# A change to a kernel

A Trainium2 kernel in Tile. Each change is traced through the code before it is run; then its result is given, and at the end why.

## The inputs

The reference program's inputs, by name, type and shape:

~~~text
x: float32 [2, 1024, 256]
cond_2048: float32 [2, 512]
cond_1024: float32 [2, 256]
mask_BxS_ik0: int32 [2, 1024]
mask_BxS_ff1: float32 [2, 1024]
L0_cond_ln_g: float32 [256]
L0_cond_ln_b: float32 [256]
L0_cond_ada_w: float32 [768, 512]
L0_cond_ada_b: float32 [768]
L0_cond_in_proj_w: float32 [1024, 256]
L0_cond_conv_w: float32 [512, 4]
L0_cond_conv_b: float32 [512]
L0_cond_x_proj_w: float32 [96, 512]
L0_cond_dt_proj_w: float32 [512, 64]
L0_cond_dt_proj_b: float32 [512]
L0_cond_A_log: float32 [512, 16]
L0_cond_D_param: float32 [512]
L0_cond_out_proj_w: float32 [256, 512]
L1_cond_norm1_g: float32 [256]
L1_cond_norm1_b: float32 [256]
L1_cond_norm2_g: float32 [256]
L1_cond_norm2_b: float32 [256]
L1_cond_Wx: float32 [512, 256]
L1_cond_bx: float32 [512]
L1_cond_Wz: float32 [512, 256]
L1_cond_bz: float32 [512]
L1_cond_Wf: float32 [256, 512]
L1_cond_bf: float32 [256]
L1_cond_Wada: float32 [768, 512]
L1_cond_bada: float32 [768]
L1_cond_Wc1: float32 [512, 512]
L1_cond_bc1: float32 [512]
L1_cond_Wc2: float32 [512, 512]
L1_cond_bc2: float32 [512]
L1_cond_Wdbc1: float32 [96, 512]
L1_cond_Wdt1: float32 [512, 64]
L1_cond_bdt1: float32 [512]
L1_cond_Alog1: float32 [512, 16]
L1_cond_Dp1: float32 [512]
L1_cond_Wdbc2: float32 [96, 512]
L1_cond_Wdt2: float32 [512, 64]
L1_cond_bdt2: float32 [512]
L1_cond_Alog2: float32 [512, 16]
L1_cond_Dp2: float32 [512]
L2_cond_norm_scale: float32 [256]
L2_cond_norm_bias: float32 [256]
L2_cond_Wq: float32 [256, 256]
L2_cond_bq: float32 [256]
L2_cond_Wk: float32 [256, 256]
L2_cond_bk: float32 [256]
L2_cond_Wv: float32 [256, 256]
L2_cond_bv: float32 [256]
L2_cond_film_emb_W: float32 [512, 512]
L2_cond_film_emb_b: float32 [512]
L2_cond_film_norm_scale: float32 [256]
L2_cond_film_norm_bias: float32 [256]
L2_cond_film_out_W: float32 [256, 256]
L2_cond_film_out_b: float32 [256]
L3_cond_norm_w: float32 [256]
L3_cond_norm_b: float32 [256]
L3_cond_q_w: float32 [256, 256]
L3_cond_q_b: float32 [256]
L3_cond_k_w: float32 [256, 256]
L3_cond_k_b: float32 [256]
L3_cond_v_w: float32 [256, 256]
L3_cond_v_b: float32 [256]
L3_cond_emb_w: float32 [512, 512]
L3_cond_emb_b: float32 [512]
L3_cond_sb_norm_w: float32 [256]
L3_cond_sb_norm_b: float32 [256]
L3_cond_out_w: float32 [256, 256]
L3_cond_out_b: float32 [256]
~~~

## The kernel

This version passes the check below. Parts that the changes do not touch are left out, as marked.

~~~python
from contextlib import ExitStack
import concourse.bass as bass
import concourse.tile as tile
from concourse import mybir
from concourse._compat import with_exitstack
from concourse.bass import ts
from concourse.bass_utils import run_bass_kernel_spmd
from concourse.masks import make_identity
F32 = mybir.dt.float32
I32 = mybir.dt.int32
AF = mybir.ActivationFunctionType
ALU = mybir.AluOpType
AX = mybir.AxisListType
B, T, D, DI, N, R = 2, 1024, 256, 512, 16, 64
H, DH = 16, 16
P = 128
NT = T // P
NS, DS = 4, 32
# ... lines 19 to 24 stand in the diff
    ("ln_g0", 2), ("ln_b0", 2), ("ada_b0", 4), ("conv_w", 16), ("conv_b", 4),
    ("dt_b0", 4), ("D0", 4), ("Alog0", 64),
    ("n2g", 2), ("n2b", 2), ("bx", 4), ("bz", 4), ("bc1", 4), ("bc2", 4),
    ("dt_b1", 4), ("dt_b2", 4), ("D1", 4), ("D2", 4), ("Alog1", 64), ("Alog2", 64),
    ("ng2", 2), ("nb2", 2), ("bk2", 2), ("emb_b2", 4), ("fg2", 2), ("fb2", 2),
    ("ng3", 2), ("nb3", 2), ("bq3", 4), ("bk3", 4), ("emb_b3", 4), ("fg3", 2), ("fb3", 2),
    ("mask3", 16),
):
    _COLS[_name] = (_NCOLS, _n)
    _NCOLS += _n
_ROWS = {n: i for i, n in enumerate(("bf1", "bq2", "bv2", "bo2", "bv3", "bo3"))}
@with_exitstack
def kernel_body(ctx: ExitStack, tc: tile.TileContext, a: dict, out: bass.AP):
    nc = tc.nc
# ... lines 39 to 45 stand in the diff
    home = [act]
    def abuf(shape=(P, T), dtype=F32):
        return home[0].tile(list(shape), dtype, tag="act", name="act_t")
    wides = []
    def wide(tag="wide"):
        bufs = {"dA": 2, "ys": 1, "wide": 3}[tag]
        return wides[-1].tile([P, T], F32, tag=tag, name=f"{tag}_t", bufs=bufs)
    def bank():
        return psC.tile([P, 512], F32, tag="bank", name="bank_t")
    def hb():
# ... lines 56 to 61 stand in the diff
    nc.sync.dma_start(cT, a["condT"])
    mcol_i = const.tile([P, B * NT], I32, tag="mcol_i", name="mcol_i")
    nc.sync.dma_start(mcol_i, a["mask_i_cols"])
    ident = const.tile([P, P], F32, tag="ident", name="ident")
    make_identity(nc, ident)
    ones = const.tile([1, P], F32, tag="ones", name="ones")
    nc.gpsimd.memset(ones, 1.0)
    eps = const.tile([P, 1], F32, tag="eps", name="eps")
    nc.gpsimd.memset(eps, EPS)
    one = const.tile([P, 1], F32, tag="one", name="one")
    nc.gpsimd.memset(one, 1.0)
# ... lines 73 to 86 left out
    fold = const.tile([P, DS], F32, tag="fold", name="fold")
    nc.vector.tensor_reduce(fold, ident.rearrange("p (c n) -> p c n", n=NS), AX.X, ALU.add)
    keep = const.tile([P, B * NT], F32, tag="keep", name="keep")
    nc.vector.tensor_scalar(keep, mcol_i, 1.0, None, ALU.not_equal)
    def col(name, i=0, n=1):
        at, size = _COLS[name]
        assert i + n <= size
        return cols[:, at + i : at + i + n]
    def row(name):
        t = small.tile([1, D], F32, tag="row", name="row", bufs=1)
# ... lines 97 to 99 left out
    for i in range(3):
        t = const.tile([P, 64], F32, tag=f"negA{i}", name=f"negA{i}")
        nc.scalar.activation(t, col(f"Alog{i}", 0, 64), AF.Exp)
        nc.vector.tensor_scalar_mul(t, t, -1.0)
        negA.append(t)
    sc = const.tile([P, 4, B], F32, tag="sc", name="sc")
    nc.scalar.activation(sc, cT, AF.Silu)
    def small_t(shape, tag, bufs=2):
        return small.tile(list(shape), F32, tag=tag, name=tag, bufs=bufs)
    def load_k(name, width):
# ... lines 110 to 116 stand in the diff
        o = const.tile([P, n, B], F32, tag=f"cc_{bias}", name=f"cc_{bias}")
# ... lines 118 to 124 stand in the diff
        nc.vector.tensor_tensor(
            o, ps[:, : n * B].rearrange("p (c b) -> p c b", b=B),
            col(bias, 0, n).unsqueeze(2).to_broadcast([P, n, B]), ALU.add,
        )
        return o
    def cond_rows(w, scb, brow, at, b, name):
# ... lines 131 to 140 stand in the diff
        s = const.tile([P, 2, B], F32, tag=f"{name}s", name=f"{name}s")
        o = const.tile([P, 2, B], F32, tag=f"{name}o", name=f"{name}o")
        for c in range(2):
            nc.vector.tensor_scalar(
                s[:, c, :], mod[:, scale_at + c, :], 1.0, None, ALU.add
            )
            nc.vector.scalar_tensor_tensor(
                o[:, c, :], s[:, c, :], col(bias, c), mod[:, shift_at + c, :], ALU.mult, ALU.add
            )
            nc.vector.tensor_scalar(s[:, c, :], s[:, c, :], col(g, c), None, ALU.mult)
        return s, o
    def spread_cond():
        scb = abuf((P, 4, B, P))
        nc.vector.tensor_copy(scb, sc.unsqueeze(3).to_broadcast([P, 4, B, P]))
# ... lines 155 to 166 stand in the diff
        nc.sync.dma_start(brow, a["ada_row1"])
        w = load_k("ada_w1", 3 * D)
        g1 = abuf((P, 2, D))
        nc.sync.dma_start(g1[:, 0, :], a["norm1_g"].partition_broadcast(P))
        nc.sync.dma_start(g1[:, 1, :], a["norm1_b"].partition_broadcast(P))
        yield
        for b in range(B):
            o = cond_rows(w, scb, brow, 0, b, f"shift1_{b}")
            yield
            s = cond_rows(w, scb, brow, D, b, f"scale1_{b}")
            yield
            cond["gate1"].append(cond_rows(w, scb, brow, 2 * D, b, f"gate1_{b}"))
            t = small_t((P, D), "t")
            nc.gpsimd.tensor_scalar(s, s, 1.0, None, ALU.add)
            nc.gpsimd.tensor_tensor(t, s, g1[:, 1, :], ALU.mult)
            nc.gpsimd.tensor_tensor(o, o, t, ALU.add)
            nc.gpsimd.tensor_tensor(s, s, g1[:, 0, :], ALU.mult)
            cond["s1"].append(s)
            cond["o1"].append(o)
            yield
        for i in (2, 3):
            w = load_k(f"emb_w{i}", 2 * D)
            cond[f"aff{i}"] = affine(
                cond_cols(w, f"emb_b{i}", 4), 0, 2, f"fg{i}", f"fb{i}", f"aff{i}"
            )
            yield
    def weight(name, k, width):
        t = wp.tile([P, k, width], F32, tag=f"w{k * width}", name=f"w_{name}")
        nc.sync.dma_start(t, a[name].rearrange("(k p) m -> p k m", p=P))
        return t
    def weight64(name):
        t = wp.tile([R, DI], F32, tag="dt", name=f"w_{name}")
        nc.sync.dma_start(t, a[name])
        return t
    def positions(src, i):
        return src[ts(i, 512), :].rearrange("(t p) d -> p t d", p=P)
    def pipe(*pairs):
        last = None
        for make, use in pairs:
            if last is not None:
                last[0](last[1])
            last = (use, make())
            yield
        last[0](last[1])
        yield
    def stats(src):
        mv = small_t((P, 4, 2), "mv", 4)
        for j in range(4):
            st = small_t((P, 6), "st", 4)
            nc.vector.bn_stats(st, src[:, j, :])
            nc.vector.bn_aggr(mv[:, j, :], st)
        return mv
    def root(mv):
        r = small_t((P, 4), "rstd", 4)
        nc.scalar.activation(r, mv[:, :, 1], AF.Ln, bias=eps)
        nc.scalar.activation(r, r, AF.Exp, scale=-0.5)
        return r
    def refine(mv, r):
        q = small_t((P, 4), "newt", 4)
        nc.vector.scalar_tensor_tensor(q, mv[:, :, 1], EPS, r, ALU.add, ALU.mult)
        nc.vector.tensor_tensor(q, q, r, ALU.mult)
        nc.vector.tensor_scalar(q, q, -0.5, 1.5, ALU.mult, ALU.add)
        nc.vector.tensor_tensor(r, r, q, ALU.mult)
        nc.vector.scalar_tensor_tensor(q, mv[:, :, 0], -1.0, r, ALU.mult, ALU.mult)
        return q
    def scaled(src, r, q):
        o = abuf((P, 4, D))
        for j in range(4):
            nc.scalar.activation(
                o[:, j, :], src[:, j, :], AF.Identity,
                bias=q[:, j : j + 1], scale=r[:, j : j + 1],
            )
        return o
    def normed(src, res):
        mvs = []
        for t in src:
            mvs.append(stats(t))
            yield
        rs = [root(mv) for mv in mvs]
        yield
        qs = [refine(mv, r) for mv, r in zip(mvs, rs)]
        yield
        for t, r, q in zip(src, rs, qs):
            res.append(scaled(t, r, q))
            yield
    def channels(src, dst, func, scale, bias):
# ... lines 253 to 259 stand in the diff
                dst[c][:, ts(i, 512)], ps, func, bias=bias(c), scale=scale(c)
            )
        return pipe(*(
            (lambda i=i, c=c: turn(i, c), lambda ps, i=i, c=c: take(i, c, ps))
            for i in range(2) for c in range(2)
        ))
    def project(w, wat, src, m, ch):
# ... lines 267 to 304 stand in the diff
    def heads4(w, src):
        pair = [wide() for _ in range(2)]
        for j in range(4):
            r = slice(32 * j, 32 * j + 32)
            nc.tensor.matmul(
                pair[j // 2][:, ts(j % 2, 512)], w(r), src(r), start=True, stop=True
            )
        return pair
    def diag(v, name):
        t = small_t((P, P), name, 1 if name != "dgD" else 2)
        nc.gpsimd.tensor_scalar(t, ident, v, None, ALU.mult)
        return t
    def ssm_inputs(key, u, w_xp, w_dt, dt_b, st):
        dbl = abuf((R + 2 * N, T))
# ... lines 319 to 325 stand in the diff
            return ps
        def take(ch, ps):
            nc.scalar.copy(dbl[:, ts(ch, 512)], ps[: R + 2 * N, :])
        yield from pipe(*(
            (lambda ch=ch: low(ch), lambda ps, ch=ch: take(ch, ps)) for ch in range(2)
        ))
# ... lines 332 to 361 stand in the diff
            nc.sync.dma_start(xt[i], positions(a["x"][b], i))
        w_in = weight("in_w", 2, 2 * DI)
        yield
        o = []
        yield from normed(xt, o)
        xn = [abuf() for _ in range(2)]
        s0, o0 = cond["aff0"]
        yield from channels(
            o, xn, AF.Identity, lambda c: s0[:, c, b : b + 1], lambda c: o0[:, c, b : b + 1]
        )
        w_xp, w_dt = weight("xp_w0", 4, R + 2 * N), weight64("dt_w0")
        u = []
        st["u"] = dbuf((DI, T), f"u0{b}")
# ... lines 375 to 406 stand in the diff
        def one_way(i, st):
            wz = weight(f"c{i}_w", 4, DI)
            w_xp, w_dt = weight(f"xp_w{i}", 4, R + 2 * N), weight64(f"dt_w{i}")
            st["u"] = dbuf((DI, T), f"u{i}{b}")
            z = []
            yield from projected(
                wz, 0, mz, AF.Identity, lambda m: col(f"bc{i}", m), z, True, st["u"]
            )
            yield from ssm_inputs(f"{i}{b}", z, w_xp, w_dt, f"dt_b{i}", st)
        def first():
            xt = [abuf((P, 4, D)) for _ in range(2)]
            for i in range(2):
# ... lines 419 to 425 stand in the diff
                nc.vector.tensor_tensor(v, v, twice(cond["s1"][b], 4), ALU.mult)
                nc.gpsimd.tensor_tensor(v, v, twice(cond["o1"][b], 4), ALU.add)
                yield
            o = []
            yield from normed(skip, o)
            for i, v in enumerate(skip):
                nc.gpsimd.tensor_tensor(v, v, twice(cond["gate1"][b], 4), ALU.mult)
                nc.gpsimd.tensor_tensor(xt[i], xt[i], v, ALU.add)
                nc.sync.dma_start(positions(st1["x"], i), xt[i])
                yield
            xn.extend(abuf() for _ in range(2))
            yield from channels(
                o, xn, AF.Identity, lambda c: col("n2g", c), lambda c: col("n2b", c)
            )
            yield from projected(
                w_xz, DI, xn, AF.Identity, lambda m: col("bz", m), mz
# ... lines 442 to 448 stand in the diff
    def residual(y, w, bias, gate, src, dst):
        def part(v, t2):
            return v[ts(t2, 2 * P), :].rearrange("(t p) d -> p t d", p=P)
        def make(t2):
            xr = small_t((P, 2, D), "xr")
            nc.sync.dma_start(xr, part(src, t2))
            return xr, by_position(w, y, t2, bias)
        def use(t2, v):
            xr, ps = v
            t = small_t((P, 2, D), "t2")
            nc.vector.tensor_tensor(t, ps, twice(gate), ALU.mult)
            nc.gpsimd.tensor_tensor(xr, xr, t, ALU.add)
            nc.sync.dma_start(part(dst, t2), xr)
        return pipe(*(
            (lambda t2=t2: make(t2), lambda v, t2=t2: use(t2, v)) for t2 in range(NT // 2)
        ))
# ... lines 465 to 486 stand in the diff
        def load_bc(self, k):
            for w in range(2):
                t = bcp.tile([P, T], F32, tag="bc", name="bc")
                at = w * N + k * NS
                nc.sync.dma_start(
                    t,
# ... lines 493 to 560 stand in the diff
                nc.vector.tensor_tensor(t, self.ys[d], self.rest[d]["g"], ALU.mult)
                self.res.append(t)
            else:
                if d == 0:
# ... lines 565 to 620 stand in the diff
        for _ in steps:
            pass
    def stylize(b, xb, y, aff, w_o, bias, last):
        s, o = cond[aff]
        hT = [abuf() for _ in range(2)]
        yn = []
        run(normed(y, yn))
        run(channels(
            yn, hT, AF.Silu, lambda c: s[:, c, b : b + 1], lambda c: o[:, c, b : b + 1]
        ))
        for t2 in range(NT // 2):
            ps = by_position(w_o, hT, t2, bias)
            xs = xb[t2 // 2][:, ts(t2 % 2, 2), :]
            nc.vector.tensor_tensor(xs, xs, ps, ALU.add)
# ... lines 635 to 638 left out
    def normed_channels(xb, g, bias):
        xn = [abuf() for _ in range(2)]
        o = []
        run(normed(xb, o))
        run(channels(o, xn, AF.Identity, lambda c: col(g, c), lambda c: col(bias, c)))
        return xn
    def layer2(b, xb, w2):
        xn = normed_channels(xb, "ng2", "nb2")
        mneg_i = abuf((P, T), I32)
        nc.sync.dma_start(mneg_i, a["mask_i"][b].partition_broadcast(P))
        mneg = abuf()
        nc.vector.tensor_scalar(mneg, mneg_i, 1.0, NEG, ALU.is_equal, ALU.mult)
        kp = [abuf((P, 4, D)) for _ in range(2)]
        for c in range(2):
            kT = abuf()
            for ch in range(2):
                nc.vector.scalar_tensor_tensor(
                    kT[:, ts(ch, 512)], project(w2, D, xn, c, ch), col("bk2", c),
                    mneg[:, ts(ch, 512)], ALU.add, ALU.add,
# ... lines 658 to 661 left out
            nc.scalar.activation(kT, kT, AF.Exp, bias=mx, accum_out=sm)
            nc.vector.reciprocal(sm, sm)
            nc.vector.tensor_scalar(kT, kT, sm, None, ALU.mult)
            for i in range(2):
                ps = bank()
                for j in range(4):
                    nc.tensor.transpose(ps[:, ts(j, P)], kT[:, ts(4 * i + j, P)], ident)
                nc.scalar.copy(
# ... lines 670 to 672 left out
        vp = [abuf((P, 4, D)) for _ in range(2)]
        for t2 in range(NT // 2):
            ps = by_position(w2[:, :, 2 * D : 3 * D], xn, t2, r_bv2)
            for i in range(2):
                t = 2 * t2 + i
                nc.vector.tensor_scalar(
                    vp[t // 4][:, t % 4, :], ps[:, i, :],
                    keep[:, b * NT + t : b * NT + t + 1], None, ALU.mult,
                )
        r_bq2 = row("bq2")
        qT = [abuf() for _ in range(2)]
        rq = small.tile([P, NT, H], F32, tag="rq", name="rq")
        for t2 in range(NT // 2):
            ps = by_position(w2[:, :, 0:D], xn, t2, r_bq2)
# ... lines 687 to 691 left out
            nc.vector.tensor_tensor(
                qv, pv, mx.unsqueeze(2).to_broadcast([P, 2 * H, DH]), ALU.subtract
            )
            nc.scalar.activation(q, q, AF.Exp)
            rv = rq[:, ts(t2, 2), :].rearrange("p t h -> p (t h)")
            nc.vector.tensor_reduce(rv, qv, AX.X, ALU.add)
            nc.vector.reciprocal(rv, rv)
            ps = bank()
            for c in range(2):
                for i in range(2):
                    nc.tensor.transpose(ps[:, ts(2 * c + i, P)], q[:, i, ts(c, P)], ident)
            for c in range(2):
                nc.scalar.copy(qT[c][:, ts(t2, 256)], ps[:, ts(c, 256)])
        at = small.tile([P, 2, P], F32, tag="at", name="at")
# ... lines 706 to 730 left out
    def layer3(b, xb, w_qk, w_vo):
        xn = normed_channels(xb, "ng3", "nb3")
# ... lines 733 to 737 left out
        for t2 in range(NT // 2):
# ... lines 739 to 742 left out
            for i in range(2):
                nc.vector.tensor_scalar(
                    v[:, i, :, 0:DH], ps[:, i, :].rearrange("p (h e) -> p h e", e=DH),
                    col("mask3", b * NT + 2 * t2 + i), None, ALU.mult,
                )
            va.append(v)
        ya = []
        for g in range(4):
            qa, ka = abuf(), abuf()
            for ch in range(2):
                nc.scalar.activation(
                    qa[:, ts(ch, 512)], project(w_qk, 0, xn, g, ch), AF.Identity,
                    bias=col("bq3", g),
                )
                ps = bank()
                for k in range(2):
                    nc.tensor.matmul(
                        ps, w_qk[:, k, 512 + g * P : 512 + (g + 1) * P], xn[k][:, ts(ch, 512)],
# ... lines 761 to 763 left out
                nc.scalar.activation(
                    ka[:, ts(ch, 512)], ps, AF.Identity, bias=col("bk3", g)
                )
            mx = abuf((P, NT, P))
# ... lines 768 to 781 left out
            for ch in range(2):
                ps = bank()
                for t in range(4):
                    nc.tensor.transpose(ps[:, ts(t, P)], mx[:, 4 * ch + t, :], ident)
# ... lines 786 to 788 left out
            def scores(step):
                ch, t = divmod(step, NT)
                return heads4(lambda r: ka[r, ts(t, P)], lambda r: qa[r, ts(ch, 512)])
            yg = abuf()
            ahead = scores(0)
            for step in range(2 * NT):
                ch, t = divmod(step, NT)
                if t == 0:
                    av = bank()
                es = [hb() for _ in range(2)]
                for e, ps in zip(es, ahead):
                    nc.scalar.activation(e, ps, AF.Exp)
                if step + 1 < 2 * NT:
                    ahead = scores(step + 1)
                for j in range(4):
                    nc.tensor.matmul(
                        av[32 * j : 32 * j + 32, :],
                        va[t // 2][:, t % 2, 4 * g + j, :], es[j // 2][:, ts(j % 2, 512)],
# ... lines 807 to 810 left out
            ya.append(yg)
        y = [abuf((P, 4, D)) for _ in range(2)]
        for t in range(NT):
            ps = bank()
            for g in range(4):
                nc.tensor.transpose(ps[:, ts(g, P)], ya[g][:, ts(t, P)], ident)
# ... lines 817 to 819 left out
            nc.vector.tensor_tensor(
                y[t // 4][:, t % 4, :].rearrange("p (h e) -> p h e", e=DH),
                pv[:, :, 0:DH], rs.to_broadcast([P, H, DH]), ALU.mult,
            )
        stylize(b, xb, y, "aff3", w_vo[:, :, D:], row("bo3"), True)
    x0 = [dbuf((T, D), f"x0{b}") for b in range(B)]
    x2 = [dbuf((T, D), f"x2{b}") for b in range(B)]
    with ExitStack() as s:
# ... lines 828 to 834 stand in the diff
        s01 = Scan("01", negA[0], "D0", False, True)
        s10 = Scan("10", negA[1], "D1", False, False)
        s20 = Scan("20", negA[2], "D2", True, True, s10)
        s11 = Scan("11", negA[1], "D1", False, False)
        s21 = Scan("21", negA[2], "D2", True, True, s11)
        p00, p01 = layer0(0, s00.st), layer0(1, s01.st)
        p10, p20 = layer1(0, x0[0], s10.st, s20.st)
        p11, p21 = layer1(1, x0[1], s11.st, s21.st)
        later = cond_later()
        def out0(b, y):
            yield from residual(
                y, weight("out_w0", 4, D), None, cond["gate0"][b], a["x"][b], x0[b]
            )
        def out1(b, x1, y):
            yield from residual(
# ... lines 850 to 862 stand in the diff
                lambda: None,
                lambda: behind.add(out1(0, s10.st["x"], s20.res), p21),
                lambda: None,
                lambda: behind.add(out1(1, s11.st["x"], s21.res)),
            ],
        )
        while behind.queue:
            behind.step()
    home[0] = ctx.enter_context(tc.tile_pool(name="act2", bufs=20))
    wides.append(ctx.enter_context(tc.tile_pool(name="psA", bufs=3, space=bass.MemoryType.PSUM)))
    w2 = weight("w2", 2, 4 * D)
    xb = []
    for b in range(B):
        xb.append([abuf((P, 4, D)) for _ in range(2)])
# ... lines 877 to 879 left out
    w_qk = weight("qk_w3", 2, 2 * DI)
    w_vo = weight("vo_w3", 2, 2 * D)
    for b in range(B):
        layer3(b, xb[b], w_qk, w_vo)
def _layout(i):
    import numpy as np
    f = {k: np.asarray(v) for k, v in i.items()}
    def cols(v):
        return v.reshape(-1, P).T
    def cols2(v):
        return v.reshape(-1, P, v.shape[1]).transpose(1, 0, 2).reshape(P, -1)
    def states(v):
        o = v.reshape(DI // DS, DS, NK, NS).transpose(1, 3, 0, 2)
        return o.reshape(P, -1)
    def heads(v, const_at=None):
        o = np.zeros((*v.shape[:-1], H, 32), v.dtype)
        o[..., :DH] = v.reshape(*v.shape[:-1], H, DH)
        if const_at is not None:
            o[..., const_at] = 1.0
        return o.reshape(*v.shape[:-1], H * 32)
    by_name = {
        "ln_g0": cols(f["L0_cond_ln_g"]), "ln_b0": cols(f["L0_cond_ln_b"]),
        "ada_b0": cols(f["L0_cond_ada_b"][: 2 * D]),
        "conv_w": cols2(f["L0_cond_conv_w"]), "conv_b": cols(f["L0_cond_conv_b"]),
# ... lines 904 to 906 left out
        "bx": cols(f["L1_cond_bx"]), "bz": cols(f["L1_cond_bz"]),
# ... lines 908 to 924 left out
    arrays = {
        "x": f["x"],
        "condT": f["cond_2048"].T.reshape(4, P, B).transpose(1, 0, 2),
# ... lines 928 to 932 left out
        "ada_w0": f["L0_cond_ada_w"].T, "ada_row0": f["L0_cond_ada_b"][None, :],
        "ada_w1": f["L1_cond_Wada"].T, "ada_row1": f["L1_cond_bada"][None, :],
        "norm1_g": f["L1_cond_norm1_g"], "norm1_b": f["L1_cond_norm1_b"],
        "emb_w2": f["L2_cond_film_emb_W"], "emb_w3": f["L3_cond_emb_w"],
        "in_w": f["L0_cond_in_proj_w"].T, "xp_w0": f["L0_cond_x_proj_w"].T,
        "dt_w0": f["L0_cond_dt_proj_w"].T, "out_w0": f["L0_cond_out_proj_w"].T,
        "xz_w": np.concatenate([f["L1_cond_Wx"].T, f["L1_cond_Wz"].T], axis=1),
        "c1_w": f["L1_cond_Wc1"].T, "c2_w": f["L1_cond_Wc2"].T,
        "xp_w1": f["L1_cond_Wdbc1"].T, "dt_w1": f["L1_cond_Wdt1"].T,
        "xp_w2": f["L1_cond_Wdbc2"].T, "dt_w2": f["L1_cond_Wdt2"].T,
        "f_w": f["L1_cond_Wf"].T,
# ... lines 944 to 950 left out
def kernel(**inputs):
# ... lines 952 to 963 left out
~~~

## The check

Each version is built for the chip and then run in the instruction-level simulator with its race detector on. The run must end, and the outputs must be finite and agree with the reference within bounds. A version can fail by a data race, a semaphore race, a deadlock, NaN or inf, wrong values, a read of memory that it has not written, or a refusal by the build. The simulator fills memory that was never written with NaN and refuses most reads of bytes that still belong to an earlier tile. Tile gives a tile its slot at its first write; tiles of one tag take their slots in the order in which the code first writes them, while other ready work may be reordered; a deadlock over slots is found when the kernel is built. The race detector takes semaphore waits and drains, with what follows from them, as order. Queue order serves between TensorE's matmuls and transposes, except in the row-tile case below; on another engine it does not order a compute instruction's write after an earlier compute instruction's read, whatever the distance. It also counts as data races, when nothing orders them, two engines on one PSUM bank and 32-partition quadrant, reads included; two matmuls from different row tiles of one tiling mode into one bank and quadrant; and two Pool instructions in which different Q7 cores both read or both write the same 16 partitions, the cores being counted from each operand's start partition. A wait on an engine's compute instruction covers its earlier compute instructions. Most reads of SBUF or PSUM bytes last written under another tensor's name are refused, padding included.

## Change 1, to the kernel above

~~~diff
--- before.py
+++ after.py
@@ -19,6 +19,7 @@
 NK = N // NS
 EPS = 1e-5
 NEG = -1e30
+RATES = (800, 800, 800, 800, 800, 800)
 _COLS = {}
 _NCOLS = 0
 for _name, _n in (
@@ -39,7 +40,7 @@
     const = ctx.enter_context(tc.tile_pool(name="const", bufs=1))
     wp = ctx.enter_context(tc.tile_pool(name="wp", bufs=1))
     act = ctx.enter_context(tc.tile_pool(name="act", bufs=13))
-    hbp = ctx.enter_context(tc.tile_pool(name="hbp", bufs=5))
+    hbp = ctx.enter_context(tc.tile_pool(name="hbp", bufs=6))
     small = ctx.enter_context(tc.tile_pool(name="small", bufs=2))
     dram = ctx.enter_context(tc.tile_pool(name="dram", bufs=1, space=bass.MemoryType.DRAM))
     psC = ctx.enter_context(tc.tile_pool(name="psC", bufs=2, space=bass.MemoryType.PSUM))
@@ -56,6 +57,13 @@
         return hbp.tile([P, T], F32, tag="hb", name="hb_t")
     def dbuf(shape, name):
         return dram.tile(list(shape), F32, tag=name, name=name)
+    work = [0]
+    def mm(o, w, x, **kw):
+        work[0] += x.shape[-1]
+        nc.tensor.matmul(o, w, x, **kw)
+    def flip(o, x):
+        work[0] += P // 2
+        nc.tensor.transpose(o, x, ident)
     cols = const.tile([P, _NCOLS], F32, tag="cols", name="cols")
     nc.sync.dma_start(cols, a["cols"])
     cT = const.tile([P, 4, B], F32, tag="cT", name="cT")
@@ -110,7 +118,7 @@
         tiles = []
         for k in range(4):
             t = abuf((P, width))
-            nc.sync.dma_start(t, a[name][ts(k, P), :])
+            nc.sync.dma_start(t, a[name][ts(k, P), :width])
             tiles.append(t)
         return tiles
     def cond_cols(w, bias, n):
@@ -118,7 +126,7 @@
         ps = bank()
         for c in range(n):
             for k in range(4):
-                nc.tensor.matmul(
+                mm(
                     ps[:, c * B : (c + 1) * B], w[k][:, ts(c, P)], sc[:, k, :],
                     start=(k == 0), stop=(k == 3),
                 )
@@ -131,10 +139,8 @@
         o = const.tile([P, D], F32, tag=name, name=name)
         ps = bank()
         for k in range(4):
-            nc.tensor.matmul(
-                ps[:, :D], scb[:, k, b, :], w[k][:, at : at + D], start=(k == 0), stop=False
-            )
-        nc.tensor.matmul(ps[:, :D], ones, brow[:, at : at + D], start=False, stop=True)
+            mm(ps[:, :D], scb[:, k, b, :], w[k][:, at : at + D], start=(k == 0), stop=False)
+        mm(ps[:, :D], ones, brow[:, at : at + D], start=False, stop=True)
         nc.scalar.copy(o, ps[:, :D])
         return o
     def affine(mod, scale_at, shift_at, g, bias, name):
@@ -155,12 +161,23 @@
         return scb
     cond = {"gate1": [], "s1": [], "o1": []}
     def cond_first():
-        w = load_k("ada_w0", 3 * D)
+        w = load_k("ada_w0", 2 * D)
         cond["aff0"] = affine(cond_cols(w, "ada_b0", 4), 2, 0, "ln_g0", "ln_b0", "aff0")
-        scb = spread_cond()
-        brow = abuf((1, 3 * D))
-        nc.sync.dma_start(brow, a["ada_row0"])
-        cond["gate0"] = [cond_rows(w, scb, brow, 2 * D, b, f"gate0_{b}") for b in range(B)]
+        def gates():
+            scb = spread_cond()
+            brow, w = abuf((1, D)), abuf((P, 4, D))
+            nc.sync.dma_start(brow, a["ada_row0"][:, 2 * D :])
+            nc.sync.dma_start(
+                w, a["ada_w0"][:, 2 * D :].rearrange("(k p) m -> p k m", p=P)
+            )
+            yield
+            cond["gate0"] = []
+            for b in range(B):
+                cond["gate0"].append(
+                    cond_rows([w[:, k, :] for k in range(4)], scb, brow, 0, b, f"gate0_{b}")
+                )
+                yield
+        return gates()
     def cond_later():
         scb = spread_cond()
         brow = abuf((1, 3 * D))
@@ -253,7 +270,7 @@
         def turn(i, c):
             ps = bank()
             for j in range(4):
-                nc.tensor.transpose(ps[:, ts(j, P)], src[i][:, j, ts(c, P)], ident)
+                flip(ps[:, ts(j, P)], src[i][:, j, ts(c, P)])
             return ps
         def take(i, c, ps):
             nc.scalar.activation(
@@ -267,38 +284,53 @@
         ps = bank()
         n = len(src)
         for k in range(n):
-            nc.tensor.matmul(
+            mm(
                 ps, w[:, k, wat + m * P : wat + (m + 1) * P], src[k][:, ts(ch, 512)],
                 start=(k == 0), stop=(k == n - 1),
             )
         return ps
-    def projected(w, wat, src, func, bias, res, keep=True, to=None):
+    def silu(t):
+        nc.scalar.activation(t, t, AF.Silu)
+        nc.scalar.preload_act_table_set("natural_log_exp_and_others")
+    def projected(w, wat, src, func, bias, res, keep=True, to=None, count=None):
         def take(m, ch, ps):
             if ch == 0:
                 res.append(abuf())
             kw = {} if bias is None else {"bias": bias(m)}
-            nc.scalar.activation(res[-1][:, ts(ch, 512)], ps, func, **kw)
-            if ch == 1:
-                if to is not None:
-                    nc.sync.dma_start(to[ts(m, P), :], res[-1])
-                if not keep:
-                    res.pop()
-        return pipe(*(
-            (lambda m=m, ch=ch: project(w, wat, src, m, ch),
-             lambda ps, m=m, ch=ch: take(m, ch, ps))
-            for m in range(4) for ch in range(2)
-        ))
+            nc.scalar.activation(res[-1][:, ts(ch, 512)], ps, AF.Identity, **kw)
+        def leave(m):
+            if func is AF.Silu:
+                silu(res[-1])
+            if to is not None:
+                nc.sync.dma_start(to[ts(m, P), :], res[-1])
+            if not keep:
+                res.pop()
+            if count is not None:
+                count.append(m)
+        ps = project(w, wat, src, 0, 0)
+        yield
+        for m in range(4):
+            take(m, 0, ps)
+            ps = project(w, wat, src, m, 1)
+            yield
+            take(m, 1, ps)
+            if m < 3:
+                ps = project(w, wat, src, m + 1, 0)
+            if func is AF.Silu:
+                yield
+            leave(m)
+            yield
     def by_position(w, src, t2, bias=None):
         ps = bank().rearrange("p (t d) -> p t d", t=2)
         n = len(src)
         for i in range(2):
             for k in range(n):
-                nc.tensor.matmul(
+                mm(
                     ps[:, i, :], src[k][:, ts(2 * t2 + i, P)], w[:, k, :],
                     start=(k == 0), stop=(bias is None and k == n - 1),
                 )
             if bias is not None:
-                nc.tensor.matmul(ps[:, i, :], ones, bias, start=False, stop=True)
+                mm(ps[:, i, :], ones, bias, start=False, stop=True)
         return ps
     def twice(v, n=2):
         return v.unsqueeze(1).to_broadcast([P, n, D])
@@ -319,7 +351,7 @@
         def low(ch):
             ps = bank()
             for k in range(4):
-                nc.tensor.matmul(
+                mm(
                     ps[: R + 2 * N, :], w_xp[:, k, :], u[k][:, ts(ch, 512)],
                     start=(k == 0), stop=(k == 3),
                 )
@@ -332,30 +364,32 @@
         st["bc"] = dbuf((2 * N, T), f"bc_{key}")
         nc.sync.dma_start(st["bc"], dbl[R : R + 2 * N, :])
         st["dt"] = dbuf((2, DI, T), f"dt_{key}")
-        made = []
         def high(d, ch):
             ps = bank()
-            nc.tensor.matmul(
-                ps, w_dt[:, ts(d, P)], dbl[:R, ts(ch, 512)], start=True, stop=True
-            )
+            mm(ps, w_dt[:, ts(d, P)], dbl[:R, ts(ch, 512)], start=True, stop=True)
             return ps
-        def parts(d, ch, ps):
-            if ch == 0:
-                made.append((abuf(), abuf()))
-            dt, dtu = made[-1]
+        def parts(d, ch, ps, dt, dtu):
             nc.scalar.activation(dt[:, ts(ch, 512)], ps, AF.Abs, bias=col(dt_b, d))
             nc.scalar.activation(dtu[:, ts(ch, 512)], ps, AF.Relu, bias=col(dt_b, d))
-            if ch == 1:
-                nc.scalar.activation(dt, dt, AF.Exp, scale=-1.0)
-                nc.scalar.activation(dt, dt, AF.Ln, bias=one)
-                nc.gpsimd.tensor_tensor(dt, dt, dtu, ALU.add)
-                nc.sync.dma_start(st["dt"][0, ts(d, P), :], dt)
-                nc.gpsimd.tensor_tensor(dtu, dt, u[d], ALU.mult)
-                nc.sync.dma_start(st["dt"][1, ts(d, P), :], dtu)
-        yield from pipe(*(
-            (lambda d=d, ch=ch: high(d, ch), lambda ps, d=d, ch=ch: parts(d, ch, ps))
-            for d in range(4) for ch in range(2)
-        ))
+        ps = high(0, 0)
+        yield
+        for d in range(4):
+            dt, dtu = abuf(), abuf()
+            parts(d, 0, ps, dt, dtu)
+            ps = high(d, 1)
+            yield
+            parts(d, 1, ps, dt, dtu)
+            yield
+            nc.scalar.activation(dt, dt, AF.Exp, scale=-1.0)
+            nc.scalar.activation(dt, dt, AF.Ln, bias=one)
+            if d < 3:
+                ps = high(d + 1, 0)
+            yield
+            nc.gpsimd.tensor_tensor(dt, dt, dtu, ALU.add)
+            nc.sync.dma_start(st["dt"][0, ts(d, P), :], dt)
+            nc.gpsimd.tensor_tensor(dtu, dt, u[d], ALU.mult)
+            nc.sync.dma_start(st["dt"][1, ts(d, P), :], dtu)
+            st["have"].append(d)
     def layer0(b, st):
         xt = [abuf((P, 4, D)) for _ in range(2)]
         for i in range(2):
@@ -375,32 +409,31 @@
         st["g"] = dbuf((DI, T), f"g0{b}")
         for m in range(4):
             dg = [diag(col("conv_w", 4 * m + j), f"dg{j}") for j in range(4)]
-            xin = abuf()
-            def take(ch, ps):
-                nc.scalar.copy(xin[:, ts(ch, 512)], ps)
-            yield from pipe(*(
-                (lambda ch=ch: project(w_in, 0, xn, m, ch), lambda ps, ch=ch: take(ch, ps))
-                for ch in range(2)
-            ))
+            xin, t = abuf(), abuf()
             def conv(ch):
                 ps = bank()
                 for j in range(4):
                     lag = j if ch == 0 else 0
-                    nc.tensor.matmul(
+                    mm(
                         ps[:, lag:], dg[3 - j], xin[:, 512 * ch + lag - j : 512 * ch + 512 - j],
                         start=(j == 0), stop=(j == 3),
                     )
                 return ps
-            t = abuf()
-            def silu(ch, ps):
-                nc.scalar.activation(t[:, ts(ch, 512)], ps, AF.Silu, bias=col("conv_b", m))
-            yield from pipe(*(
-                (lambda ch=ch: conv(ch), lambda ps, ch=ch: silu(ch, ps)) for ch in range(2)
-            ))
+            def shifted(ch, ps):
+                nc.scalar.activation(t[:, ts(ch, 512)], ps, AF.Identity, bias=col("conv_b", m))
+            yield from pipe(
+                (lambda: project(w_in, 0, xn, m, 0), lambda ps: nc.scalar.copy(xin[:, :512], ps)),
+                (lambda: project(w_in, 0, xn, m, 1), lambda ps: nc.scalar.copy(xin[:, 512:], ps)),
+                (lambda: conv(0), lambda ps: shifted(0, ps)),
+                (lambda: conv(1), lambda ps: shifted(1, ps)),
+            )
+            silu(t)
             nc.sync.dma_start(st["u"][ts(m, P), :], t)
             u.append(t)
-        yield from projected(w_in, DI, xn, AF.Silu, None, [], False, st["g"])
         yield from ssm_inputs(f"0{b}", u, w_xp, w_dt, "dt_b0", st)
+        yield from projected(
+            w_in, DI, xn, AF.Silu, None, [], False, st["g"], st["gates"]
+        )
     def layer1(b, x0, st1, st2):
         mz = []
         xn = []
@@ -419,7 +452,7 @@
                 nc.sync.dma_start(xt[i], positions(x0, i))
             w_xz = weight("xz_w", 2, 2 * DI)
             st1["x"] = dbuf((T, D), f"x1{b}")
-            yield
+            yield 2 * T
             skip = []
             yield from normed(xt, skip)
             for v in skip:
@@ -442,7 +475,7 @@
             )
             st2["g"] = dbuf((DI, T), f"g1{b}")
             yield from projected(
-                w_xz, 0, xn, AF.Silu, lambda m: col("bx", m), [], False, st2["g"]
+                w_xz, 0, xn, AF.Silu, lambda m: col("bx", m), [], False, st2["g"], st2["gates"]
             )
             yield from one_way(1, st1)
         return first(), one_way(2, st2)
@@ -465,22 +498,30 @@
     class Behind:
         def __init__(self):
             self.queue = []
+            self.credit = 0
         def add(self, *steps):
             self.queue.extend(steps)
         def step(self):
             while self.queue:
+                at = work[0]
                 try:
-                    next(self.queue[0])
-                    return
+                    least = next(self.queue[0])
+                    return max(work[0] - at, least or 256)
                 except StopIteration:
                     self.queue.pop(0)
-        def finish(self, steps):
-            while any(steps is q for q in self.queue):
+            return 0
+        def slot(self, columns):
+            self.credit = min(self.credit + columns, 2 * T)
+            while self.queue and self.credit > 0:
+                self.credit -= self.step()
+        def until(self, done):
+            while not done():
+                assert self.queue
                 self.step()
     behind = Behind()
     class Scan:
         def __init__(self, key, nA, Dp, rev, gate, add=None):
-            self.st = {"key": key}
+            self.st = {"key": key, "have": [], "gates": []}
             self.nA, self.Dp, self.rev, self.gate, self.add = nA, Dp, rev, gate, add
             self.bc = [[None] * NK, [None] * NK]
             self.sp, self.ys, self.rest, self.res = {}, {}, {}, []
@@ -493,68 +534,71 @@
                     self.st["bc"][at : at + NS, :].unsqueeze(0).to_broadcast([DS, NS, T]),
                 )
                 self.bc[w][k] = t
-        def load_spread(self, c):
-            self.sp[c] = []
-            for w in range(2):
-                t = spread.tile([P, T], F32, tag=f"sp{w}", name=f"sp{w}")
-                nc.sync.dma_start(
-                    t,
-                    self.st["dt"][w, c * DS : (c + 1) * DS, :]
-                    .unsqueeze(1).to_broadcast([DS, NS, T]),
-                )
-                self.sp[c].append(t)
+        def load_spread(self, c, w):
+            behind.until(lambda: len(self.st["have"]) > c // 4)
+            t = spread.tile([P, T], F32, tag=f"sp{w}", name=f"sp{w}")
+            nc.sync.dma_start(
+                t,
+                self.st["dt"][w, c * DS : (c + 1) * DS, :]
+                .unsqueeze(1).to_broadcast([DS, NS, T]),
+            )
+            self.sp[c, w] = t
         def load_rest(self, d):
             srcs = {"u": self.st["u"]}
             if self.add is not None:
                 srcs["y"] = self.add.st["y"]
-            if self.gate:
-                srcs["g"] = self.st["g"]
             self.rest[d] = {"D": diag(col(self.Dp, d), "dgD")}
             for key, src in srcs.items():
-                t = fin.tile(
-                    [P, T], F32, tag=f"f{key}", name=f"f{key}", bufs=2 if key == "g" else 1
-                )
+                t = fin.tile([P, T], F32, tag=f"f{key}", name=f"f{key}")
                 nc.sync.dma_start(t, src[ts(d, P), :])
                 self.rest[d][key] = t
+        def load_gate(self, d):
+            if self.gate:
+                behind.until(lambda: len(self.st["gates"]) > d)
+                t = fin.tile([P, T], F32, tag="fg", name="fg")
+                nc.sync.dma_start(t, self.st["g"][ts(d, P), :])
+                self.rest[d]["g"] = t
         def decay(self, c, k):
             dA = wide("dA")
             at = c * NK + k
-            nc.scalar.activation(dA, self.sp[c][0], AF.Exp, scale=self.nA[:, at : at + 1])
+            nc.scalar.activation(dA, self.sp[c, 0], AF.Exp, scale=self.nA[:, at : at + 1])
             return dA
         def inputs(self, c, k):
             e = hb()
-            nc.gpsimd.tensor_tensor(e, self.sp[c][1], self.bc[0][k], ALU.mult)
+            nc.gpsimd.tensor_tensor(e, self.sp[c, 1], self.bc[0][k], ALU.mult)
             return e
         def tile(self, c, k, dA, e):
-            h = e if k == NK - 1 else dA
+            far = k % 2 == 1 and c % 2 == 0
+            h = e if far else dA
             if self.rev:
                 nc.vector.tensor_tensor_scan(
                     h[:, ::-1], dA[:, ::-1], e[:, ::-1], 0.0, ALU.mult, ALU.add
                 )
             else:
                 nc.vector.tensor_tensor_scan(h, dA, e, 0.0, ALU.mult, ALU.add)
-            eng = nc.gpsimd if k == NK - 1 else nc.vector
+            eng = nc.gpsimd if far else nc.vector
             eng.tensor_tensor(e, h, self.bc[1][k], ALU.mult)
-        def fold(self, c, k, e):
-            d, at = divmod(c, 4)
-            if at == 0 and k == 0:
-                self.ys[d] = wide("ys")
-                rest = self.rest[d]
-                for ch in range(2):
-                    nc.tensor.matmul(
-                        self.ys[d][:, ts(ch, 512)], rest["D"], rest["u"][:, ts(ch, 512)],
-                        start=True, stop=False,
-                    )
-                    if self.add is not None:
-                        nc.tensor.matmul(
-                            self.ys[d][:, ts(ch, 512)], ident, rest["y"][:, ts(ch, 512)],
-                            start=False, stop=False,
-                        )
+        def begin(self, d):
+            self.ys[d] = wide("ys")
+            rest = self.rest[d]
             for ch in range(2):
                 nc.tensor.matmul(
-                    self.ys[d][at * DS : (at + 1) * DS, ts(ch, 512)], fold,
-                    e[:, ts(ch, 512)], start=False, stop=(k == NK - 1),
-                )
+                    self.ys[d][:, ts(ch, 512)], rest["D"], rest["u"][:, ts(ch, 512)],
+                    start=True, stop=False,
+                )
+                if self.add is not None:
+                    nc.tensor.matmul(
+                        self.ys[d][:, ts(ch, 512)], ident, rest["y"][:, ts(ch, 512)],
+                        start=False, stop=False,
+                    )
+        def fold(self, d, cp, k, es):
+            for ch in range(2):
+                for j, e in enumerate(es):
+                    at = (2 * cp + j) * DS
+                    nc.tensor.matmul(
+                        self.ys[d][at : at + DS, ts(ch, 512)], fold, e[:, ts(ch, 512)],
+                        start=False, stop=(k == NK - 1),
+                    )
         def finish(self, d):
             t = yp.tile([P, T], F32, tag="y", name="y")
             if self.gate:
@@ -565,56 +609,79 @@
                     self.st["y"] = dbuf((DI, T), f"y_{self.st['key']}")
                 nc.scalar.copy(t, self.ys[d])
                 nc.sync.dma_start(self.st["y"][ts(d, P), :], t)
-    def chain(scans, ready, rates, after):
-        tiles = [(i, c, k) for i in range(len(scans)) for c in range(DI // DS) for k in range(NK)]
-        dA, e = {}, {}
-        owed = 0.0
-        loaded = set()
-        def load(i, c):
-            if i < len(scans) and c <= last_c and (i, c) not in loaded:
-                loaded.add((i, c))
-                scans[i].load_spread(c)
-        def ahead(n, made, kind):
-            if n < len(tiles) and n not in made:
-                i, c, k = tiles[n]
-                made[n] = getattr(scans[i], kind)(c, k)
-        last_c = DI // DS - 1
-        behind.finish(ready[0])
-        for k in range(NK):
-            scans[0].load_bc(k)
-        load(0, 0)
-        scans[0].load_rest(0)
-        for n, (i, c, k) in enumerate(tiles):
+    def chain(scans, rates, after):
+        pairs = [
+            (i, d, cp, k)
+            for i in range(len(scans)) for d in range(4) for cp in range(2) for k in range(NK)
+        ]
+        made = {"decay": {}, "inputs": {}}
+        def ahead(n, kind):
+            if n < 2 * len(pairs):
+                i, d, cp, k = pairs[n // 2]
+                made[kind][n] = getattr(scans[i], kind)(4 * d + 2 * cp + n % 2, k)
+        def fold(p):
+            i, d, cp, k = pairs[p]
+            if cp == 0 and k == 0:
+                scans[i].begin(d)
+            scans[i].fold(d, cp, k, [made["inputs"].pop(2 * p + j) for j in range(2)])
+        def following(p):
+            q = p - pairs[p][3] + NK
+            if q < len(pairs):
+                i, d, cp, _ = pairs[q]
+                return scans[i], 4 * d + 2 * cp
+        s = scans[0]
+        behind.until(lambda: s.st["have"])
+        for w in range(2):
+            s.load_spread(0, w)
+        s.load_bc(0)
+        for w in range(2):
+            s.load_spread(1, w)
+        for k in range(1, NK):
+            s.load_bc(k)
+        s.load_rest(0)
+        ahead(0, "decay")
+        ahead(0, "inputs")
+        ahead(1, "inputs")
+        for p, (i, d, cp, k) in enumerate(pairs):
             s = scans[i]
-            if k == 0:
-                if c == last_c - 1 and i + 1 < len(scans):
-                    behind.finish(ready[i + 1])
-                    scans[i + 1].load_rest(0)
-                elif c % 4 == 2 and c < last_c - 1:
-                    s.load_rest(c // 4 + 1)
-                if c == last_c and i + 1 < len(scans):
-                    scans[i + 1].load_bc(0)
-                    load(i + 1, 0)
-                else:
-                    load(i, c + 1)
-            for m in range(n, n + 2):
-                ahead(m, dA, "decay")
-            for m in range(n, n + 3):
-                ahead(m, e, "inputs")
-            owed += rates[i]
-            while owed >= 1.0:
-                behind.step()
-                owed -= 1.0
-            if k == 1 and c % 4 == 0:
-                if c:
-                    s.finish(c // 4 - 1)
-                elif i:
-                    scans[i - 1].finish(3)
+            nxt = following(p)
+            final = d == 3 and cp == 1
+            if k == 0 and nxt:
+                for w in range(2):
+                    nxt[0].load_spread(nxt[1], w)
+            if k == 1 and cp == 1:
+                if d < 3:
+                    s.load_rest(d + 1)
+                elif nxt:
+                    nxt[0].load_rest(0)
+            ahead(2 * p + 2, "inputs")
+            if k == 2 and nxt:
+                nxt[0].load_spread(nxt[1] + 1, 1)
+            ahead(2 * p + 1, "decay")
+            if p:
+                fold(p - 1)
+            first = cp == 0 and k == 0
+            ended = first and p and ((i, d - 1) if d else (i - 1, 3))
+            if ended and not scans[ended[0]].gate:
+                scans[ended[0]].finish(ended[1])
+            behind.slot(rates[i])
+            s.tile(4 * d + 2 * cp, k, made["decay"].pop(2 * p), made["inputs"][2 * p])
+            if ended:
+                if scans[ended[0]].gate:
+                    scans[ended[0]].finish(ended[1])
+                if d == 0:
                     after[i - 1]()
-            s.tile(c, k, dA.pop(n), e[n])
-            s.fold(c, k, e.pop(n))
-            if c == last_c and k < NK - 1 and i + 1 < len(scans):
-                scans[i + 1].load_bc(k + 1)
+            if first:
+                s.load_gate(d)
+            ahead(2 * p + 2, "decay")
+            if k == 2 and nxt:
+                nxt[0].load_spread(nxt[1] + 1, 0)
+            ahead(2 * p + 3, "inputs")
+            behind.slot(rates[i])
+            s.tile(4 * d + 2 * cp + 1, k, made["decay"].pop(2 * p + 1), made["inputs"][2 * p + 1])
+            if final and i + 1 < len(scans):
+                scans[i + 1].load_bc(k)
+        fold(len(pairs) - 1)
         scans[-1].finish(3)
         after[-1]()
     def run(steps):
@@ -828,7 +895,7 @@
         s.enter_context(tc.manual_schedule())
         bcp, spread, fin, yp = [
             s.enter_context(tc.tile_pool(name=n, bufs=k))
-            for n, k in (("bcp", 10), ("spread", 2), ("fin", 1), ("yp", 4))
+            for n, k in (("bcp", 8), ("spread", 3), ("fin", 1), ("yp", 4))
         ]
         wides.append(s.enter_context(tc.tile_pool(name="psS", bufs=1, space=bass.MemoryType.PSUM)))
         s00 = Scan("00", negA[0], "D0", False, True)
@@ -850,13 +917,12 @@
                 y, weight("f_w", 4, D), row("bf1"), cond["gate1"][b], x1, x2[b]
             )
         behind.add(p00)
-        behind.step()
-        cond_first()
-        behind.add(p01, later)
+        for _ in range(7):
+            behind.step()
+        behind.add(cond_first(), p01, later)
         chain(
             [s00, s01, s10, s20, s11, s21],
-            [p00, later, p10, p20, p11, p21],
-            [1.1, 1.2, 1.2, 1.2, 1.2, 1.0],
+            RATES,
             [
                 lambda: behind.add(out0(0, s00.res), p10),
                 lambda: behind.add(out0(1, s01.res), p20, p11),
~~~

### Trace

1. Hunks in order.
- `RATES`: six values of 800.
- `hbp` 5 to 6 slots of 4 KiB.
- `mm` adds its streamed columns to `work`, and `flip` adds `P // 2` a transpose.
- `load_k` slices `:width`.
- `cond_first` loads only 2*D columns and returns generator `gates`, which writes `gate0_{b}` from three `act` tiles.
- `channels`, `project`, `by_position` use the counters. `projected` becomes a generator with `count`, Silu in place and a table preload.
- `ssm_inputs` fills `st["have"]`; `layer0` runs it before the gate projection. `layer1` yields `2 * T` once.
- `Behind` gets `credit`, `slot`, `until`; `finish(steps)` goes.
- `Scan`: per-half spread loads, `load_gate` with one `fg` slot, `begin`/`fold` over pairs.
- `chain` walks 32 pairs per scan, without `ready`.
- `bcp` 10 to 8, `spread` 2 to 3; seven steps precede `cond_first()`.

2. Space. In the scan block, act 52 + hbp 24 + bcp 32 + spread 24 + fin 12 + yp 16 = 160 KiB. Before it was 52 + 20 + 40 + 16 + 16 + 16 = 160. With act2 it is 52 + 80 + 24 = 156. The peak does not grow. PSUM: psC 2 banks, dA 4, ys 2, which is eight.

3. Gates. `a["ada_w0"][:, 2 * D :]` is [512, 256] and fills [P, 4, D]. `cond_rows` reads `w[k][:, 0:D]` and `brow[:, 0:D]`, both written by DMA. `out0` evaluates `cond["gate0"][b]` lazily, and `gates` stands ahead of it in the queue. After seven steps p00 has just finished `normed`, so `cond["aff0"]` exists before its eighth step reads it.

4. hb slots. At pair p, the live e tiles are 2p-2 to 2p+1; `ahead(2 * p + 2, "inputs")` makes five. `fold(p - 1)` drops two, then 2p+3 makes four. Six slots suffice. dA: tile 2p+1 is made while 2p lives and 2p-1 is spent, so two suffice.

5. Spread and bc slots. Three `sp1` tiles (c, c+1, next) live after k=0. At k=2 the fourth load follows `ahead(2 * p + 2, "inputs")`, which is the last read of c's `sp1` (its k=3). For `sp0` the load follows the k=3 decay likewise. `load_bc(k)` for the next scan follows both last reads of that k, so 8 slots serve. Closed.

6. fin and ys. `load_rest(d + 1)` comes at cp=1, k=1, after `begin(d)` at pair k=1 of cp=0. `load_gate(d)` comes after the `finish` that reads the older `fg`. `begin(d)` runs one pair after `finish(d-1)`. The folds all have K=128 and differ in column tile only, so no row-tile conflict arises.

7. act slots. In `layer0`'s `ssm_inputs`, u takes 4, xn 2, dbl 1, and dt/dtu 2 with at most 2 more draining: 11 of 13. `cond_first` holds 4 beside xt 2 and o 2.

8. The yp slots. `finish` takes `t = yp.tile([P, T], F32, tag="y", ...)` with four slots. A gated scan keeps all four tiles in `self.res`, and `out0` reads them: `by_position(w, y, t2, bias)` reads every `src[k]` for each t2. Question: are the four tiles of s00 fully read, in code order, before `s01.finish(0)` writes a fifth? The old code called `behind.finish(ready[i + 1])` with `ready[1] = later`, so p01 and later were done before s01 started. That block is removed, and only `until` on `have` and `gates` replaces it. The backlog has to be counted.

9. Costs, as max(columns, 256) per step. A layer0 generator:
- first yield 256, normed 6 × 256 = 1536, channels 5 × 256 = 1280;
- each m: 1024 + 1024 + 2042 + 2048 + 256 = 6394, four give 25576;
- low 2048 + 2048 + 256 = 4352; high 512 + 3 × 1280 + 1024 = 5376;
- gate projection 1024 + 3 × 2304 + 1536 = 9472.

Total 47848. `gates`: 256 + 2 × 1280 = 2816. `later`: 256 + 6 × 1280 + 2 × 256 = 8448. `out0`: 4 × 2048 + 256 = 8448.

10. Progress. At p=0 `load_gate(0)` drives p00 for free through `leave(0)`; m=1, 2, 3 remain: 2304 + 2304 + 1536 = 6144. After that each slot pays 800, two slots per pair. Up to pair 40 credit never nears the 2048 cap, because every slot spends it to zero or below.
- Before pair 28: 55 slots, 44000 columns. `have[0]` of p01 lies at 6144 + 2816 + 35304 = 44264, so `until` gives a few hundred columns free at most.
- Pair 32: about 51500 spent; p01's first gate row lies at 50664, so `load_gate(0)` forces nothing or little. Here `after[0]` appends `out0(0, s00.res)` and p10, behind p01's rest and `later`.
- Pair 40 is the first of d=1 in s01, so `ended = (1, 0)`. `finish(0)` runs after the first slot of pair 40: 80 paid slots, 64000 columns, plus the few hundred free and at most one overshoot of about 2048.

11. Needed through the last `make` of `out0(0)`: 6144 + 2816 + 47848 + 8448 + 8192 = 73448. Available is at most about 66400. At pair 40 the queue stands near the end of `later` or the first step of `out0`; its last reads of the y tiles are still about nine slots away. Does any `until` reach it in between? `load_spread` for s01 waits on p01's `have`, `load_gate(1)` on p01's `gates` and comes after the `finish`. Neither reaches `out0`.

12. Consequence. `nc.vector.tensor_tensor(t, self.ys[d], ...)` in `s01.finish(0)` needs a yp slot. All four are held by s00's tiles, whose last readers are matmuls written later. The block is under `tc.manual_schedule()`, so the code order stands. Those matmuls fill two psC banks and then need `use`, a VectorE op queued behind the waiting `finish`. The Trainium skill states VectorE's queue is strict FIFO, so the wait closes on itself.

13. Remaining places. Silu in place on an `act` tile is on one engine, with waits supplied by Tile. `s20` reads `y_10` rows after `s10.finish` writes them, since `load_rest(3)` comes at d=2 and `finish(3)` at d=0. The `load_k` slice keeps shapes equal.

14. Weighing. Slots of hb, spread, bc and fin close. The yp tag does not: at a uniform rate of 800 the backlog puts `out0(0)` behind the fifth y tile by about 7000 columns, beyond any rounding in the count. This depends on no timing and is expected while the kernel is being built, as a deadlock over slots.

Verdict before the run: it deadlocks (chance of passing: 8 in 100).

### Result

The version deadlocked.

~~~text
DeadlockException: Deadlock detected!
Tile fg_1804 (needed by I-1805, InstDMACopy from kernel.py::559) is waiting for a slot of tag 'fg' (without tag= or offset=, a tile's tag is its name) of pool 'fin' (bufs=1); all of that tag's slots are held by fg_1548.
Tile y_1802 (needed by I-1803, InstTensorTensor from kernel.py::605) is waiting for a slot of tag 'y' (without tag= or offset=, a tile's tag is its name) of pool 'yp' (bufs=4); all of that tag's slots are held by y_1067, y_1281, y_1546, y_846.
Tile dA_t_1849 (needed by I-1850, InstActivation from kernel.py::564) is waiting for a slot of tag 'dA' of pool 'psS' (bufs=2); all of that tag's slots are held by dA_t_1781, dA_t_1806.
If the tiles on a line above must be live at the same time, raise bufs= for their tag or give some of them another tag.
  line 1026, in kernel: with tile.TileContext(nc) as tc:
~~~

## Trying a fix

Steps 8 to 12 found it: `y_1802`, for `I-1803`, is the fifth `yp` tile, and `y_846`, `y_1067`, `y_1281`, `y_1546` await `out0(0)`. `fg_1804` and `dA_t_1849` wait behind it. `finish` must drain earlier readers for every scan, whatever `RATES` gives; `s10` and `s11` are exposed too.

~~~diff
--- before.py
+++ after.py
@@ -663,4 +663,6 @@
             first = cp == 0 and k == 0
             ended = first and p and ((i, d - 1) if d else (i - 1, 3))
+            if ended:
+                behind.until(lambda: not any(q.res for q in scans[: ended[0]]))
             if ended and not scans[ended[0]].gate:
                 scans[ended[0]].finish(ended[1])
@@ -913,8 +915,10 @@
                 y, weight("out_w0", 4, D), None, cond["gate0"][b], a["x"][b], x0[b]
             )
+            y.clear()
         def out1(b, x1, y):
             yield from residual(
                 y, weight("f_w", 4, D), row("bf1"), cond["gate1"][b], x1, x2[b]
             )
+            y.clear()
         behind.add(p00)
         for _ in range(7):
~~~

Each `res` is emptied only after its residual has issued all reads, and `after` queues that residual before the next scan's `finish(0)`. So four slots suffice in code order. The drain adds no tile and at most starts the following generator one step early. Its steps use `psC`, `act`, `wp`, `small` and `const`, besides `dram` tiles, not the scan's pools. A second fault hidden behind the deadlock, such as a race in the new order, remains the main risk. Chance of passing: 82 in 100.

The patched version passed the check.

The run confirms that draining before `finish` removes the deadlock and hides no second fault for the check; the patched version was not run on a chip. It cures the fault and keeps the budget elsewhere, giving up pacing where `until` runs outside `credit`. "`finish` must drain" is too strong: `after` could instead put `out0` at the head of the queue. "not the scan's pools" misses that `dgD` uses `small`, under its own tag.

## Why change 1 failed

A waiting tile gets a slot only once the last access to an earlier tile, read or write, has finished, so that access must not depend on work behind the waiting write. Under `tc.manual_schedule()`, a reader written after that write is safe only when neither its engine's queue nor its data leads back to the write. Other engines do go on past the waiting write: in the message `dA_t_1806`, made after `y_1802`, already holds its slot. The rule rests on the check's text, the code and the message. Before the change, `ready[1] = later` emptied the queue up to `out0`, whose five steps then came next, well before the fifth `y`.

On a chip. The build stops while the instructions are being ordered, so no program exists and nothing reaches a chip.

The trace in hindsight. The verdict was right, by the real cause: steps 8 to 11 decided it, and their column counts recompute. Step 12 has a false route: "Those matmuls fill two psC banks and then need `use`". At most about one `make` is written before `fold(40)`. That fold needs tile 81's product from VectorE, behind the waiting `finish`, and the later `make` matmuls stand behind it on TensorE, so the loop closes there at the latest (likely; the message names no TensorE instruction). Step 14's shortfall of "about 7000 columns" is only the least; without overshoot it is about 9200. The space, `hb`, `spread` and `bcp` closures of steps 2, 4 and 5 agree with the patched version, which leaves those lines alone and passes.

To carry over. When a change replaces a forced completion by a budget of background work, count, for every tag whose tiles are read by that work, whether the last queued reader is written before the code's next tile of the tag, with everything ahead of it in the queue included. If it is written later and every slot of the tag is held by such tiles, check whether its engine's queue, where `tc.manual_schedule()` fixes it, or its data makes it wait for work behind that tile's first write; if so for all of them, the build deadlocks.
